# A change to a kernel

A Trainium2 kernel in Tile for eight cores. Each change is traced through the code before it is run; then its result is given, and at the end why.

## The inputs

From the reference program:

~~~python
kernel_name = 'mk_macaron_d2_jaxref_r8_421d48'
~~~

The reference program's inputs, by name, type and shape, before any split over the cores:

~~~text
L0_attn_hidden_states: bfloat16 [4, 512, 256]
L0_attn_q_w: bfloat16 [256, 256]
L0_attn_q_b: bfloat16 [256]
L0_attn_k_w: bfloat16 [256, 256]
L0_attn_k_b: bfloat16 [256]
L0_attn_v_w: bfloat16 [256, 256]
L0_attn_v_b: bfloat16 [256]
L0_attn_o_w: bfloat16 [256, 256]
L0_attn_o_b: bfloat16 [256]
L0_ffn_router_w: bfloat16 [32, 256]
L0_ffn_gate_w: bfloat16 [32, 96, 256]
L0_ffn_up_w: bfloat16 [32, 96, 256]
L0_ffn_down_w: bfloat16 [32, 256, 96]
L1_attn_D_param: bfloat16 [256]
L1_attn_log_dt: bfloat16 [256]
L1_attn_A_real_log: bfloat16 [256, 8]
L1_attn_A_imag: bfloat16 [256, 8]
L1_attn_C_re: bfloat16 [256, 8]
L1_attn_C_im: bfloat16 [256, 8]
L1_ffn_gate_w: bfloat16 [8, 256]
L1_ffn_shared_wg: bfloat16 [352, 256]
L1_ffn_shared_wu: bfloat16 [352, 256]
L1_ffn_shared_wd: bfloat16 [256, 352]
L1_ffn_exp_wg: bfloat16 [8, 176, 256]
L1_ffn_exp_wu: bfloat16 [8, 176, 256]
L1_ffn_exp_wd: bfloat16 [8, 256, 176]
~~~

## The kernel

This version passes the check below.

~~~python
import numpy as np
import ml_dtypes
from concourse import mybir
from concourse.masks import make_identity
AX = ("core_a", "core_b", "hbm")
BF = mybir.dt.bfloat16
HF = mybir.dt.float16
F32 = mybir.dt.float32
ACT = mybir.ActivationFunctionType
OP = mybir.AluOpType
GROUPS = [list(range(8))]
def input_shard_spec():
    return {
        "L0_attn_hidden_states": (None, AX, None),
        "L0_attn_q_w": (AX, None),
        "L0_attn_k_w": (AX, None),
        "L0_attn_v_w": (AX, None),
        "L0_attn_o_w": (AX, None),
        "L0_ffn_gate_w": (AX, None, None),
        "L0_ffn_up_w": (AX, None, None),
        "L0_ffn_down_w": (AX, None, None),
        "L1_ffn_shared_wg": (AX, None),
        "L1_ffn_shared_wu": (AX, None),
        "L1_ffn_shared_wd": (None, AX),
        "L1_ffn_exp_wg": (AX, None, None),
        "L1_ffn_exp_wu": (AX, None, None),
        "L1_ffn_exp_wd": (AX, None, None),
    }
def kernel(tc, ins, outs):
    from contextlib import ExitStack
    with ExitStack() as es:
        build(tc, ins, outs, es)
class Op:
    def __init__(self, eng, cost, fn, lat, table, takes, bias):
        self.eng, self.cost, self.fn, self.lat = eng, cost, fn, lat
        self.table, self.takes, self.bias = table, takes, bias
        self.deps, self.users = [], []
        self.path = 0.0
        self.locks = None
        self.end = None
class Slots:
    def __init__(self, n):
        self.free = [0.0] * n
class Plan:
    LAT = {"PE": 0.2, "ACT": 0.19, "DVE": 0.13, "POOL": 0.1, "DQ": 0.35, "SP": 0.0, "IN": 0.0}
    def __init__(self):
        self.ops = []
        self.writers, self.readers = {}, {}
        self.slot_users = {}
        self.bias = 0.0
    def op(self, eng, cost, fn=None, r=(), w=(), table=None, takes=None, after=(), lat=None, bias=None):
        o = Op(eng, cost, fn, self.LAT[eng] if lat is None else lat, table, takes, self.bias if bias is None else bias)
        deps = set(after)
        for k in r:
            deps.update(self.writers.get(k, ()))
        for k in w:
            deps.update(self.writers.get(k, ()))
            deps.update(self.readers.get(k, ()))
        for k in r:
            self.readers.setdefault(k, []).append(o)
        for k in w:
            self.writers[k] = [o]
            self.readers[k] = []
        for k in (*r, *w):
            if k in self.slot_users:
                self.slot_users[k].append(o)
        if takes is not None:
            self.slot_users[takes[1]] = [o]
        o.deps = list(deps)
        for d in deps:
            d.users.append(o)
        self.ops.append(o)
        return o
    def schedule(self):
        for o in reversed(self.ops):
            o.path = o.cost + max((u.path + o.lat for u in o.users), default=0.0)
        for o in self.ops:
            o.prio = o.path + o.bias
        left = {o: len(o.deps) for o in self.ops}
        avail = [o for o in self.ops if not o.deps]
        free = {}
        table, lock = None, None
        held = {k: list(v) for k, v in self.slot_users.items()}
        holder = {}
        order = []
        while avail:
            best = None
            per = {}
            for o in avail:
                t = 0.0
                for d in o.deps:
                    t = max(t, d.end + (d.lat if d.eng != o.eng or o.eng not in ("PE", "DQ") else 0.0))
                if o.takes is not None:
                    f = min(o.takes[0].free)
                    if f == float("inf"):
                        continue
                    t = max(t, f)
                if lock is not None and o.table == "silu":
                    continue
                ready = t
                if o.table is not None and o.table != table:
                    ready = t - 1.283
                st = max(free.get(o.eng, 0.0), ready)
                per.setdefault(o.eng, []).append((st, t, o))
            for e, c in per.items():
                t0 = min(x[0] for x in c)
                win = 0.12 if e != "PE" else 0.06
                st, t, o = max((x for x in c if x[0] <= t0 + (0.3 if x[2].prio > 2000 else win)), key=lambda x: x[2].prio)
                if best is None or st < best[0]:
                    best = (st, t, o)
            assert best is not None, "the plan holds every slot"
            st, t, o = best
            avail.remove(o)
            if o.table is not None:
                if o.table != table:
                    st += 1.283
                    table = o.table
                st = max(st, t)
            if o.locks is not None:
                lock = o.locks or None
            o.start = st
            o.end = st + o.cost
            free[o.eng] = o.end
            if o.takes is not None:
                slots, key = o.takes
                i = slots.free.index(min(slots.free))
                slots.free[i] = float("inf")
                holder[key] = (slots, i)
            for key in list(holder):
                h = held[key]
                if o in h:
                    h.remove(o)
                    if not h:
                        slots, i = holder.pop(key)
                        slots.free[i] = max(u.end + u.lat for u in self.slot_users[key])
            order.append(o)
            for u in o.users:
                left[u] -= 1
                if not left[u]:
                    avail.append(u)
        assert len(order) == len(self.ops)
        order.sort(key=lambda o: o.start)
        return order
class Buf:
    def __init__(self, make):
        self.make, self.tile = (make, None) if callable(make) else (None, make)
    def __getitem__(self, i):
        if self.tile is None:
            self.tile = self.make()
        return self.tile[i]
def build(tc, ins, outs, es):
    nc = tc.nc
    V, S, P, T, SY = nc.vector, nc.scalar, nc.gpsimd, nc.tensor, nc.sync
    es.enter_context(tc.manual_schedule())
    const = es.enter_context(tc.sbuf_pool(name="const", bufs=1))
    work = es.enter_context(tc.sbuf_pool(name="work", bufs=6))
    pg_pool = es.enter_context(tc.psum_pool(name="pg", bufs=2))
    pu_pool = es.enter_context(tc.psum_pool(name="pu", bufs=2))
    px_pool = es.enter_context(tc.psum_pool(name="px", bufs=1))
    pm_pool = es.enter_context(tc.psum_pool(name="pm", bufs=2))
    slots = {"pg": Slots(2), "pu": Slots(2), "pm": Slots(2), "sg": Slots(6), "h1": Slots(6), "h": Slots(6)}
    pools = {"pg": pg_pool, "pu": pu_pool, "pm": pm_pool, "sg": work, "h1": work, "h": work}
    plan = Plan()
    plan.bias = 5000.0
    op = plan.op
    uid = [0]
    def st(shape, dt, name=None):
        uid[0] += 1
        return Buf(const.tile(list(shape), dt, name=f"{name or 't'}_{uid[0]}"))
    def rot(kind, shape, dt):
        b = Buf(lambda: pools[kind].tile(list(shape), dt, name=kind))
        return b, (slots[kind], b)
    gn = st([128, 3, 256], BF, "gn")
    un = st([128, 3, 256], BF, "un")
    xin = st([128, 2, 256], BF, "xin")
    dn = st([128, 2, 4, 96], BF, "dn")
    rn = st([40, 256], BF, "rn")
    sel = st([128, 8, 128], HF, "sel")
    an = st([128, 256], BF, "an")
    bias = st([128, 4, 256], BF, "bias")
    gn1 = st([128, 2, 2, 256], BF, "gn1")
    dn1 = st([128, 2, 220], BF, "dn1")
    cst = st([128, 38], BF, "cst")
    sv = st([128, 2, 2], BF, "sv")
    sm = st([128, 4, 2, 8], BF, "sm")
    sel_np = (np.arange(32)[:, None] == (np.arange(1024) // 32)[None, :]).astype(np.float16)
    sel_d = nc.inline_tensor(sel_np, name="sel")
    cst_np = np.zeros((128, 38), np.float32)
    pp = np.arange(128)
    cst_np[:, 0:32] = (pp[:, None] % 32 // 16 == np.arange(32)[None, :] // 16)
    cst_np[:, 32:34] = (pp[:, None] % 32 // 16 == np.arange(2)[None, :])
    cst_np[:, 34:38] = (pp[:, None] // 32 == np.arange(4)[None, :])
    cst_d = nc.inline_tensor(cst_np.astype(ml_dtypes.bfloat16), name="cst")
    gsr = ins["L0_ffn_gate_w"][:, :, :].flatten_outer_dims().rearrange("(p c) h -> p c h", p=128)
    usr = ins["L0_ffn_up_w"][:, :, :].flatten_outer_dims().rearrange("(p c) h -> p c h", p=128)
    SY.dma_start(out=gn[:], in_=gsr)
    S.dma_start(out=un[:], in_=usr)
    SY.dma_start(out=xin[:], in_=ins["L0_attn_hidden_states"][:, :, :].flatten_outer_dims().rearrange("(s p) h -> p s h", s=2))
    SY.dma_start(out=rn[0:32, :], in_=ins["L0_ffn_router_w"][:, :])
    SY.dma_start(out=rn[32:40, :], in_=ins["L1_ffn_gate_w"][:, :])
    SY.dma_start(out=dn[:, 0], in_=ins["L0_ffn_down_w"][:, 0:128, :].rearrange("e h i -> h e i"))
    SY.dma_start(out=dn[:, 1], in_=ins["L0_ffn_down_w"][:, 128:256, :].rearrange("e h i -> h e i"))
    idb_t = st([128, 128], BF, "idb")
    make_identity(nc, idb_t[:])
    idb = idb_t[:]
    idh = st([128, 128], HF, "idh")
    V.tensor_copy(out=idh[:], in_=idb)
    warm = st([128, 1], F32, "warm")
    V.memset(warm[:], 0.0)
    S.activation(out=warm[:], in_=warm[:], func=ACT.Silu)
    V.memset(sel[:].rearrange("p r c -> p (r c)"), 0.0)
    SY.dma_start(out=sel[0:32].rearrange("p r c -> p (r c)"), in_=sel_d[:, :])
    negh = st([128, 1], F32, "negh")
    P.memset(negh[:], -0.5)
    idc = st([128, 128], BF, "idc")
    V.tensor_scalar(out=idc[:], in0=idb, scalar1=1.0 / 64, scalar2=None, op0=OP.mult)
    wpad = []
    for s in range(2):
        wq = st([128, 128], HF, "wpad")
        P.memset(wq[:], 0.0)
        wpad.append(wq)
    onesrow = st([128, 128], BF, "onesrow")
    P.memset(onesrow[:], 0.0)
    P.memset(onesrow[0:1, :], 1.0)
    smallrow = st([128, 128], BF, "smallrow")
    P.memset(smallrow[:], 0.0)
    P.memset(smallrow[0:1, :], 1.0 / 64)
    P.memset(bias[:], 0.0)
    vxs, bds = [], []
    for s in range(2):
        vx = st([128, 2, 8, 34], BF, "vx")
        for b in range(2):
            V.memset(vx[:, b].rearrange("p g c -> p (g c)"), 0.0)
            V.memset(vx[64 * b:64 * b + 64, b, :, 32:34], 1.0)
        vxs.append(vx)
        bd = st([128, 4, 4, 34], BF, "bd")
        bds.append(bd)
    convb = st([128, 2, 448], HF, "convb")
    P.memset(convb[:, :, 0:192], 0.0)
    for j, nm in enumerate(("q", "k", "v", "o")):
        SY.dma_start(out=an[32 * j:32 * j + 32, :], in_=ins[f"L0_attn_{nm}_w"][:, :])
    for j, nm in enumerate(("q", "k", "v", "o")):
        SY.dma_start(out=bias[0:1, j, :], in_=ins[f"L0_attn_{nm}_b"][:].unsqueeze(0))
    SY.dma_start(out=cst[:], in_=cst_d[:, :])
    for j, nm in enumerate(("g", "u")):
        ew = ins[f"L1_ffn_exp_w{nm}"]
        SY.dma_start(out=gn1[:, j, 0, :], in_=ew[0, 0:128, :])
        SY.dma_start(out=gn1[0:48, j, 1, :], in_=ew[0, 128:176, :])
        SY.dma_start(out=gn1[48:92, j, 1, :], in_=ins[f"L1_ffn_shared_w{nm}"][:, :])
    SY.dma_start(out=dn1[:, :, 0:176], in_=ins["L1_ffn_exp_wd"][0].rearrange("(k p) i -> p k i", p=128))
    SY.dma_start(out=dn1[:, :, 176:220], in_=ins["L1_ffn_shared_wd"][:, :].rearrange("(k p) i -> p k i", p=128))
    SY.dma_start(out=sv[:, 0, :], in_=ins["L1_attn_log_dt"][:].rearrange("(k p) -> p k", p=128))
    SY.dma_start(out=sv[:, 1, :], in_=ins["L1_attn_D_param"][:].rearrange("(k p) -> p k", p=128))
    for j, nm in enumerate(("A_real_log", "A_imag", "C_re", "C_im")):
        SY.dma_start(out=sm[:, j], in_=ins[f"L1_attn_{nm}"][:, :].rearrange("(k p) n -> p k n", p=128))
    for i, (key, at) in enumerate((("gn", 11.6), ("x", 12.1), ("rn", 12.6), ("dn", 13.4), ("sel", 14.6), ("an", 18.0),
                                   ("bias", 21.5), ("cst", 22.5), ("gn1", 27.4), ("dn1", 29.7), ("sm", 33.0))):
        plan.writers[key] = [op("IN", 0.0, lat=at, bias=1000.0 - i)]
    qw = st([128, 2, 256], BF, "qw")
    g1p = st([128, 2, 2, 14, 128], BF, "g1p")
    gu_all = [st([128, 8, 2, 2, 128], BF, "gu_all") for b in range(3)]
    d_all = [st([128, 8, 256], BF, "d_all") for b in range(3)]
    a_all = st([128, 8, 2, 128], BF, "a_all")
    g1_all = st([128, 8, 2, 2, 220], BF, "g1_all")
    d1_all = st([128, 13, 256], BF, "d1_all")
    d1_last = st([96, 256], BF, "d1_last")
    kvas = [st([128, 8, 136], BF, "kva") for s in range(2)]
    evs = [st([128, 8, 256], BF, "ev") for s in range(2)]
    gu_s = [st([128, 2, 2, 128], BF, "gu_s") for b in range(3)]
    d_s = [st([128, 256], BF, "d_s") for b in range(3)]
    a_s = st([128, 2, 128], BF, "a_s")
    g1_s = st([128, 2, 2, 220], BF, "g1_s")
    d1_t = st([128, 2, 256], BF, "d1_t")
    d1_s = st([16, 14, 256], BF, "d1_s")
    rT = st([128, 2, 40], BF, "rT")
    everything = [*gu_all, *d_all, a_all, g1_all, d1_all, d1_last, *kvas, *evs]
    cc = es.enter_context(tc.collective(replica_groups=GROUPS, shared_outs=[t[:] for t in everything], sems=len(everything) + 2))
    sems = list(cc.sems)
    last_send = [None]
    last_dq = []
    def send(key, src_keys, full, out, src, us, pat="R p f -> S p R f", in_order=True, part=None):
        sem = sems.pop(0)
        def go():
            inc = cc.remote_dma_broadcast_einops(out, src() if callable(src) else src, remote_sem=sem, repeat=pat)
            cc.wait_inc(sem, inc, acquire=[full[:] if part is None else part])
        t = op("POOL", 0.06, go, r=src_keys, lat=0.45, after=[last_send[0]] if in_order and last_send[0] else [])
        last_send[0] = t
        q = op("DQ", us, None, w=[key], after=[t, *last_dq])
        last_dq[:] = [q]
        return q
    def transpose_send(kind, key, parts, width, eng, dst, dst_key, cost, dt=BF, pes=0.06):
        shape, fill, src_keys = parts
        b, takes = rot(kind, shape, dt)
        op("PE", pes * width, lambda: fill(b), r=src_keys, w=[b], takes=takes)
        f = V.tensor_copy if eng == "DVE" else S.copy
        op(eng, cost, lambda: f(out=dst, in_=b[:]), r=[b], w=[dst_key])
    def fill_gu(c):
        def f(b):
            for j, src in enumerate((gn, un)):
                for k in range(2):
                    T.transpose(b[:][:, j, k, :], src[:, c, 128 * k:128 * k + 128], idb)
        return f
    def fill_d(c):
        def f(b):
            for k in range(2):
                T.transpose(b[:][:, k, :], dn[:, k].rearrange("p e (i b) -> p b (e i)", b=3)[:, c], idb)
        return f
    for c in range(3):
        transpose_send("pg", None, ([128, 2, 2, 128], fill_gu(c), ["gn"]), 4, "DVE", gu_s[c][:], f"gu_s{c}", 0.331, pes=0.12)
        send(f"gu{c}", [f"gu_s{c}"], gu_all[c], gu_all[c][:].rearrange("p r a k c -> p r (a k c)"), gu_s[c][:].rearrange("p a k c -> p (a k c)"), 2.913)
        transpose_send("pu", None, ([128, 2, 128], fill_d(c), ["dn"]), 2, "ACT", d_s[c][:].rearrange("p (k h) -> p k h", k=2), f"d_s{c}", 0.264, pes=0.12)
        send(f"d{c}", [f"d_s{c}"], d_all[c], d_all[c][:], d_s[c][:], 1.456)
    def fill_r(b):
        for k in range(2):
            T.transpose(b[:][:, k, :], rn[:, 128 * k:128 * k + 128], idb[0:40, 0:40])
    plan.bias = 4000.0
    transpose_send("pm", None, ([128, 2, 40], fill_r, ["rn"]), 2, "DVE", rT[:], "rT", 0.106)
    def fill_a(b):
        for k in range(2):
            T.transpose(b[:][:, k, :], an[:, 128 * k:128 * k + 128], idb)
    transpose_send("pm", None, ([128, 2, 128], fill_a, ["an"]), 2, "ACT", a_s[:], "a_s", 0.264)
    send("a", ["a_s"], a_all, a_all[:].rearrange("p r k c -> p r (k c)"), a_s[:].rearrange("p k c -> p (k c)"), 1.456)
    op("POOL", 0.55, lambda: P.tensor_copy(out=qw[:].rearrange("p k (r c) -> p k r c", r=8), in_=a_all[:, :, :, 0:32].rearrange("p r k c -> p k r c")), r=["a"], w=["qw"])
    plan.bias = 950.0
    def fill_g1(j):
        def f(b):
            for k in range(2):
                T.transpose(b[:][:, k, 0:128], gn1[:, j, 0, 128 * k:128 * k + 128], idb)
                T.transpose(b[:][:, k, 128:220], gn1[0:92, j, 1, 128 * k:128 * k + 128], idb[0:92, 0:92])
        return f
    for j in range(2):
        transpose_send("pm", None, ([128, 2, 220], fill_g1(j), ["gn1"]), 4, "ACT", g1_s[:, j], f"g1_s{j}", 0.418)
    send("g1", ["g1_s0", "g1_s1"], g1_all, g1_all[:].rearrange("p r a k c -> p r (a k c)"), g1_s[:].rearrange("p a k c -> p (a k c)"), 5.006)
    b_d1, tk = rot("pm", [128, 2, 256], BF)
    def fill_d1():
        for k in range(2):
            T.transpose(b_d1[:][:, 0, 128 * k:128 * k + 128], dn1[:, k, 0:128], idb)
            T.transpose(b_d1[:][0:92, 1, 128 * k:128 * k + 128], dn1[:, k, 128:220], idb)
    def copy_d1():
        S.copy(out=d1_t[:, 0, :], in_=b_d1[:][:, 0, :])
        S.copy(out=d1_t[0:92, 1, :], in_=b_d1[:][0:92, 1, :])
    def dma_d1():
        for b in range(14):
            m = 16 if b < 13 else 12
            q = 16 * (b % 8)
            SY.dma_start(out=d1_s[0:m, b, :], in_=d1_t[q:q + m, b // 8, :])
    op("PE", 0.25, fill_d1, r=["dn1"], w=[b_d1], takes=tk)
    op("ACT", 0.53, copy_d1, r=[b_d1], w=["d1_t"])
    op("SP", 7.0, dma_d1, r=["d1_t"], w=["d1_s"], lat=6.0)
    def arrange(j, k, b0, b1):
        def f():
            P.tensor_copy(
                out=g1p[:, j, k, b0:b1, :].rearrange("p b (r c) -> p b r c", r=8),
                in_=g1_all[:, :, j, k, 16 * b0:16 * b1].rearrange("p r (b c) -> p b r c", b=b1 - b0))
        return f
    def arrange_last(j, k):
        def f():
            P.tensor_copy(out=g1p[:, j, k, 13, 0:96].rearrange("p (r c) -> p r c", r=8), in_=g1_all[:, :, j, k, 208:220])
        return f
    def send_d1(after):
        last_send[0] = after
        send("d1", ["d1_s"], d1_all, d1_all[:].rearrange("p b h -> p (b h)"), d1_s[:, 0:13, :].rearrange("p b h -> p (b h)"), 2.367, pat="R p f -> S (R p) f")
        send("d1l", ["d1_s"], d1_last, d1_last[:], d1_s[0:12, 13, :], 0.137, pat="R p f -> S (R p) f")
    def arrange_all(after):
        for b0, b1 in ((11, 13), (0, 4), (4, 8), (8, 11)):
            for j in range(2):
                for k in range(2):
                    op("POOL", 0.06 + 0.125 * (b1 - b0), arrange(j, k, b0, b1), r=["g1"], after=[after], w=[("g1p", j, k, b0)])
                    if b0 == 11:
                        op("POOL", 0.2, arrange_last(j, k), r=["g1"], after=[after], w=[("g1p", j, k, 13)])
    smf, svf = st((128, 4, 2, 8), F32), st((128, 2, 2), F32)
    dt_, ar, re, er = st((128, 2), F32), st((128, 2, 8), F32), st((128, 2, 8), F32), st((128, 2, 8), F32)
    ang, rnd, cs, z = (st((128, 2, 2, 8), F32) for _ in range(4))
    nr, t1, t2, c1, c2, mr, mi, q1, q2, inv = (st((128, 2, 8), F32) for _ in range(10))
    wr, wi, taps = st((128, 4, 2, 8), F32), st((128, 4, 2, 8), F32), st((128, 4, 2), F32)
    diag = st([128, 4, 2, 128], HF, "diag")
    MAGIC = 12582912.0
    PI = 3.1415925
    dtb = dt_[:].unsqueeze(2).to_broadcast([128, 2, 8])
    def tt(o, a, b, f):
        P.tensor_tensor(out=o, in0=a, in1=b, op=f)
    def ts(o, a, s1, s2, f0, f1):
        P.tensor_scalar(out=o, in0=a, scalar1=s1, scalar2=s2, op0=f0, op1=f1)
    def pool(cost, *fs, r=(), w=(), after=()):
        def go():
            for f in fs:
                f()
        return op("POOL", cost, go, r=["tapq", *r], w=["tapq", *w], after=after)
    op("POOL", 0.35, lambda: (P.tensor_copy(out=smf[:], in_=sm[:]), P.tensor_copy(out=svf[:], in_=sv[:])), r=["sm"], w=["smf"])
    def exps_a():
        S.activation(out=dt_[:], in_=svf[:, 0, :], func=ACT.Exp)
        S.activation(out=ar[:], in_=smf[:, 0], func=ACT.Exp)
    def exps_b():
        S.activation(out=er[:], in_=re[:], func=ACT.Exp, scale=-1.0)
    ai, cr, ci = smf[:, 1], smf[:, 2], smf[:, 3]
    def cmul(orr, oi, a_r, a_i, b_r, b_i):
        pool(0.55, lambda: tt(t1[:], a_r, b_r, OP.mult), lambda: tt(t2[:], a_i, b_i, OP.mult))
        pool(0.55, lambda: tt(orr, t1[:], t2[:], OP.subtract), lambda: tt(t1[:], a_r, b_i, OP.mult))
        pool(0.55, lambda: tt(t2[:], a_i, b_r, OP.mult), lambda: tt(oi, t1[:], t2[:], OP.add))
    def tap_ops(after):
        plan.bias = 0.0
        pool(0.5, lambda: tt(ang[:, 1], smf[:, 1], dtb, OP.mult),
             lambda: ts(ang[:, 0], ang[:, 1], float(np.pi / 2), 0.0, OP.add, OP.add), r=["exps_a"], after=[after])
        pool(0.5, lambda: ts(rnd[:], ang[:], float(1 / (2 * np.pi)), MAGIC, OP.mult, OP.add),
             lambda: ts(rnd[:], rnd[:], -MAGIC, float(-2 * np.pi), OP.add, OP.mult))
        pool(0.6, lambda: tt(ang[:], ang[:], rnd[:], OP.add), lambda: ts(ang[:], ang[:], PI, -PI, OP.min, OP.max))
        op("ACT", 0.12, lambda: S.activation(out=cs[:], in_=ang[:], func=ACT.Sin), r=["tapq"], w=["sin"], table="silu")
        pool(0.5, lambda: tt(z[:], cs[:], er[:].unsqueeze(1).to_broadcast([128, 2, 2, 8]), OP.mult),
             lambda: ts(nr[:], z[:, 0], -1.0, 0.0, OP.add, OP.add), r=["sin", "exps_b"])
        cmul(c1[:], c2[:], cr, ci, nr[:], z[:, 1])
        pool(0.4, lambda: ts(mr[:], ar[:], -1.0, 0.0, OP.mult, OP.add), lambda: ts(mi[:], ai, -1.0, 0.0, OP.mult, OP.add))
        cmul(q1[:], q2[:], c1[:], c2[:], mr[:], mi[:])
        pool(0.6, lambda: tt(t1[:], ar[:], ar[:], OP.mult), lambda: tt(t2[:], ai, ai, OP.mult), lambda: tt(t1[:], t1[:], t2[:], OP.add))
        op("DVE", 0.17, lambda: V.reciprocal(out=inv[:], in_=t1[:]), r=["tapq"], w=["inv"])
        pool(0.4, lambda: tt(wr[:, 0], q1[:], inv[:], OP.mult), lambda: tt(wi[:, 0], q2[:], inv[:], OP.mult), r=["inv"])
        for j in range(3):
            cmul(wr[:, j + 1], wi[:, j + 1], wr[:, j], wi[:, j], z[:, 0], z[:, 1])
        def total():
            V.tensor_reduce(out=taps[:], in_=wr[:], axis=mybir.AxisListType.X, op=OP.add)
            V.tensor_scalar(out=taps[:], in0=taps[:], scalar1=2.0 / 64, scalar2=None, op0=OP.mult)
            V.scalar_tensor_tensor(out=taps[:, 0, :], in0=svf[:, 1, :], scalar=1.0 / 64, in1=taps[:, 0, :], op0=OP.mult, op1=OP.add)
        op("DVE", 0.6, total, r=["tapq"], w=["taps"])
        for j in range(4):
            for k in range(2):
                def mk(j=j, k=k):
                    P.tensor_scalar(out=diag[:, j, k, :], in0=idh[:], scalar1=taps[:, j, k:k + 1], scalar2=0.0, op0=OP.mult, op1=OP.add)
                op("POOL", 0.34, mk, r=["taps"], w=[("diag", j, k)])
        plan.bias = chain_bias(1)
    phase = [0]
    stats = [None, None]
    normed = [None, None]
    def chain_bias(s):
        return 3000.0 - 500.0 * s
    xp = [Buf(px_pool.tile([128, 256], F32, name=f"xp{s}")) for s in range(2)]
    x = [(xin[:, 0, :], "x", 1.0), (xin[:, 1, :], "x", 1.0)]
    def accumulate(s, lhsT, rhs, start=False):
        T.matmul(xp[s][:], lhsT=lhsT, rhs=rhs, start=start, stop=True, skip_group_check=True)
    def residual(s):
        x[s] = (xp[s][:], xp[s], 1.0 / 64)
    def layernorm_T(s, dst, dst_key, eng="ACT"):
        xa, xk, scale = x[s]
        s6, mv, ve, rs = st([128, 6], F32), st([128, 2], F32), st([128, 1], F32), st([128, 1], F32)
        xn = st([128, 256], HF, "xn")
        op("DVE", 0.335, lambda: V.bn_stats(out=s6[:], in_=xa), r=[xk], w=[s6])
        op("DVE", 0.075, lambda: V.bn_aggr(out=mv[:], in_=s6[:]), r=[s6], w=[mv])
        op("DVE", 0.069, lambda: V.tensor_scalar(out=ve[:], in0=mv[:, 1:2], scalar1=1e-5 * scale * scale, scalar2=None, op0=OP.add), r=[mv], w=[ve])
        stats[s] = op("POOL", 0.505, lambda: P.tensor_tensor(out=rs[:], in0=ve[:], in1=negh[:], op=OP.pow), r=[ve], w=[rs])
        normed[s] = op("DVE", 0.323 if xk == "x" else 0.45, lambda: V.tensor_scalar(out=xn[:], in0=xa, scalar1=mv[:, 0:1], scalar2=rs[:], op0=OP.subtract, op1=OP.mult), r=[xk, mv, rs], w=[xn])
        b, takes = rot("pm", [128, 2, 128], HF)
        def tr():
            for k in range(2):
                T.transpose(b[:][:, k, :], xn[:, 128 * k:128 * k + 128], idh[:])
        op("PE", 0.13, tr, r=[xn], w=[b], takes=takes)
        if eng == "ACT":
            op("ACT", 0.264, lambda: S.copy(out=dst, in_=b[:]), r=[b], w=[dst_key])
        else:
            normed[s] = op("DVE", 0.2, lambda: V.tensor_copy(out=dst, in_=b[:]), r=[b], w=[dst_key])
    def norm(s, eng="ACT"):
        xT = st([128, 2, 128], HF, "xT")
        layernorm_T(s, xT[:], xT, eng)
        return xT
    def router(xT, n0, n):
        b, takes = rot("pm", [128, n], F32)
        def mm():
            for k in range(2):
                T.matmul(b[:], lhsT=xT[:, k, :], rhs=rT[:, k, n0:n0 + n], start=k == 0, stop=k == 1)
        op("PE", 0.06, mm, r=[xT, "rT"], w=[b], takes=takes)
        l = st([128, n], F32, "l")
        op("DVE", 0.09, lambda: V.tensor_copy(out=l[:], in_=b[:]), r=[b], w=[l])
        return l
    def route0(s, xT):
        pl = router(xT, 0, 32)
        m8, nb, sm_ = st([128, 8], F32), st([128, 1], F32), st([128, 1], F32)
        th, dd, ee, em = (st([128, 32], F32) for _ in range(4))
        op("DVE", 0.1, lambda: V.max(out=m8[:], in_=pl[:]), r=[pl], w=[m8])
        op("DVE", 0.07, lambda: V.tensor_scalar(out=nb[:], in0=m8[:, 0:1], scalar1=-0.5, scalar2=None, op0=OP.mult), r=[m8], w=[nb])
        op("ACT", 0.171, lambda: S.activation(out=th[:], in_=pl[:], func=ACT.Tanh, bias=nb[:], scale=0.5), r=[pl, nb], w=[th])
        op("DVE", 0.085, lambda: V.tensor_scalar(out=dd[:], in0=th[:], scalar1=-1.0, scalar2=1.0, op0=OP.mult, op1=OP.add), r=[th], w=[dd])
        op("DVE", 0.269, lambda: V.reciprocal(out=dd[:], in_=dd[:]), r=[dd], w=[dd])
        op("DVE", 0.102, lambda: V.scalar_tensor_tensor(out=ee[:], in0=th[:], scalar=1.0, in1=dd[:], op0=OP.add, op1=OP.mult), r=[th, dd], w=[ee])
        op("DVE", 0.163, lambda: V.scalar_tensor_tensor(out=em[:], in0=pl[:], scalar=m8[:, 3:4], in1=ee[:], op0=OP.is_ge, op1=OP.mult, accum_out=sm_[:]), r=[pl, m8, ee], w=[em])
        op("DVE", 0.075, lambda: V.reciprocal(out=sm_[:], in_=sm_[:]), r=[em], w=[sm_])
        w = wpad[s]
        op("DVE", 0.146, lambda: V.tensor_scalar(out=w[:, 0:32], in0=em[:], scalar1=sm_[:], scalar2=None, op0=OP.mult), r=[em, sm_], w=[w])
        b, takes = rot("pm", [128, 128], HF)
        wT = st([128, 128], HF, "wT")
        op("PE", 0.06, lambda: T.transpose(b[:], w[:], idh[:]), r=[w], w=[b], takes=takes)
        op("DVE", 0.131, lambda: V.tensor_copy(out=wT[:], in_=b[:]), r=[b], w=[wT])
        wb = st([128, 8, 128], HF, "wb")
        for hf in range(2):
            def half(hf=hf):
                pw, takes = rot("pm", [128, 4, 128], F32)
                def mm():
                    for r in range(4):
                        T.matmul(pw[:][:, r, :], lhsT=sel[:, 4 * hf + r, :], rhs=wT[:], start=True, stop=True)
                op("PE", 0.25, mm, r=[wT, "sel"], w=[pw], takes=takes)
                op("ACT", 0.478, lambda: S.copy(out=wb[:, 4 * hf:4 * hf + 4, :], in_=pw[:]), r=[pw], w=[(wb, hf)])
            half()
        return wb
    def ffn0(s):
        xT = norm(s)
        plan.bias = 1500.0 - 100.0 * s
        wb = route0(s, xT)
        plan.bias = 1000.0 - 100.0 * phase[0]
        for g in range(6):
            def group(g=g, b=g // 2, hf=g % 2):
                pg, tg = rot("pg", [128, 4, 128], F32)
                pu, tu = rot("pu", [128, 4, 128], F32)
                sg, ts_ = rot("sg", [128, 4, 128], HF)
                h1, t1_ = rot("h1", [128, 4, 128], HF)
                h, th_ = rot("h", [128, 4, 128], HF)
                def mm(pd, j):
                    def f():
                        for r in range(4):
                            for k in range(2):
                                T.matmul(pd[:][:, r, :], lhsT=gu_all[b][:, 4 * hf + r, j, k, :], rhs=xT[:, k, :], start=k == 0, stop=k == 1)
                    return f
                def down():
                    for r in range(4):
                        accumulate(s, h[:][:, r, :], d_all[b][:, 4 * hf + r, :])
                op("PE", 0.53, mm(pg, 0), r=[xT, f"gu{b}"], w=[pg], takes=tg)
                op("ACT", 0.478, lambda: S.activation(out=sg[:], in_=pg[:], func=ACT.Silu), r=[pg], w=[sg], takes=ts_, table="silu")
                op("PE", 0.53, mm(pu, 1), r=[xT, f"gu{b}"], w=[pu], takes=tu)
                op("DVE", 0.602, lambda: V.scalar_tensor_tensor(out=h1[:], in0=sg[:], scalar=1.0 / 128, in1=pu[:], op0=OP.mult, op1=OP.mult), r=[sg, pu], w=[h1], takes=t1_)
                op("DVE", 0.335, lambda: V.tensor_tensor(out=h[:], in0=h1[:], in1=wb[:, 4 * hf:4 * hf + 4, :], op=OP.mult), r=[h1, (wb, hf)], w=[h], takes=th_)
                op("PE", 0.53, down, r=[h, f"d{b}"], w=[xp[s]])
            group()
        plan.bias = chain_bias(s)
        residual(s)
    def ffn1(s, last=False):
        xT = norm(s)
        plan.bias = 1500.0 - 100.0 * s
        pl = router(xT, 32, 8)
        m8, sm_, th, em = st([128, 8], F32), st([128, 1], F32), st([128, 8], F32), st([128, 8], F32)
        w = st([128, 8, 16], HF, "w1")
        wb = st([128, 128], HF, "wb1")
        op("DVE", 0.08, lambda: V.max(out=m8[:], in_=pl[:]), r=[pl], w=[m8])
        op("ACT", 0.12, lambda: S.activation(out=th[:], in_=pl[:], func=ACT.Tanh, scale=0.5), r=[pl], w=[th])
        op("DVE", 0.07, lambda: V.tensor_scalar(out=th[:], in0=th[:], scalar1=1.0, scalar2=None, op0=OP.add), r=[th], w=[th])
        op("DVE", 0.14, lambda: V.scalar_tensor_tensor(out=em[:], in0=pl[:], scalar=m8[:, 1:2], in1=th[:], op0=OP.is_ge, op1=OP.mult, accum_out=sm_[:]), r=[pl, m8, th], w=[em])
        op("DVE", 0.07, lambda: V.tensor_scalar(out=sm_[:], in0=sm_[:], scalar1=2e-20, scalar2=None, op0=OP.add), r=[em], w=[sm_])
        op("DVE", 0.075, lambda: V.reciprocal(out=sm_[:], in_=sm_[:]), r=[sm_], w=[sm_])
        op("DVE", 0.2, lambda: V.tensor_scalar(out=w[:], in0=em[:].unsqueeze(2).to_broadcast([128, 8, 16]), scalar1=sm_[:], scalar2=2.5, op0=OP.mult, op1=OP.mult), r=[em, sm_], w=[w])
        pw, takes = rot("pm", [128, 128], HF)
        op("PE", 0.06, lambda: T.transpose(pw[:], w[:].rearrange("p e c -> p (e c)"), idh[:]), r=[w], w=[pw], takes=takes)
        op("DVE", 0.131, lambda: V.tensor_copy(out=wb[:], in_=pw[:]), r=[pw], w=[wb])
        plan.bias = 1000.0 - 100.0 * phase[0]
        for b0, nb in ((11, 3), (0, 4), (4, 4), (8, 3)):
            def group(b0=b0, nb=nb):
                pg, tg = rot("pg", [128, 4, 128], F32)
                pu, tu = rot("pu", [128, 4, 128], F32)
                sg, ts_ = rot("sg", [128, 4, 128], HF)
                h1, t1_ = rot("h1", [128, 4, 128], HF)
                parts = [(128, 0, nb)] if b0 != 11 else [(128, 0, 2), (96, 2, 3)]
                def mm(pd, j):
                    def f():
                        for c in range(nb):
                            b = b0 + c
                            m = 16 if b < 13 else 12
                            for k in range(2):
                                T.matmul(pd[:][0:8 * m, c, :], lhsT=g1p[:, j, k, b, 0:8 * m], rhs=xT[:, k, :], start=k == 0, stop=k == 1)
                    return f
                def silu():
                    for np_, c0, c1_ in parts:
                        S.activation(out=sg[:][0:np_, c0:c1_, :], in_=pg[:][0:np_, c0:c1_, :], func=ACT.Silu)
                def mul():
                    for np_, c0, c1_ in parts:
                        V.scalar_tensor_tensor(out=h1[:][0:np_, c0:c1_, :], in0=sg[:][0:np_, c0:c1_, :], scalar=1.0 / 128, in1=pu[:][0:np_, c0:c1_, :], op0=OP.mult, op1=OP.mult)
                keys = lambda j: [("g1p", j, k, b0) for k in range(2)] + ([("g1p", j, k, 13) for k in range(2)] if b0 == 11 else [])
                op("PE", 0.133 * nb, mm(pg, 0), r=[xT, *keys(0)], w=[pg], takes=tg)
                op("ACT", 0.06 + 0.105 * nb, silu, r=[pg], w=[sg], takes=ts_, table="silu")
                op("PE", 0.133 * nb, mm(pu, 1), r=[xT, *keys(1)], w=[pu], takes=tu)
                op("DVE", 0.07 + 0.133 * nb, mul, r=[sg, pu], w=[h1], takes=t1_)
                if b0 != 11:
                    h, th_ = rot("h", [128, 4, 128], HF)
                    op("DVE", 0.07 + 0.067 * nb, lambda: V.tensor_tensor(out=h[:][:, 0:nb, :], in0=h1[:][:, 0:nb, :], in1=wb[:].unsqueeze(1).to_broadcast([128, nb, 128]), op=OP.mult), r=[h1, wb], w=[h], takes=th_)
                else:
                    h = h1
                def down():
                    for c in range(nb):
                        b = b0 + c
                        if b < 13:
                            accumulate(s, h[:][:, c, :], d1_all[:, b, :])
                        else:
                            accumulate(s, h[:][0:96, c, :], d1_last[:])
                op("PE", 0.133 * nb, down, r=[h, "d1", "d1l"], w=[xp[s]])
            group()
        plan.bias = chain_bias(s)
        residual(s)
    def attn(s):
        xT = norm(s, "DVE")
        op("ACT", 0.1, lambda: S.activation(out=warm[:], in_=warm[:], func=ACT.Exp), w=["warm"], table="exp", after=[normed[s]]).locks = "exp"
        vx = vxs[s]
        pk, tk = rot("pm", [128, 256], F32)
        pq, tq = rot("pm", [128, 2, 256], F32)
        def k_bias():
            T.matmul(pk[:], lhsT=onesrow[:], rhs=bias[:, 1, :], start=True, stop=False)
        def k_mm():
            for k in range(2):
                T.matmul(pk[:], lhsT=xT[:, k, :], rhs=a_all[:, :, k, 32:64], start=False, stop=k == 1)
        def v_mm():
            T.matmul(pq[:][:, 1, :], lhsT=onesrow[:], rhs=bias[:, 2, :], start=True, stop=False)
            for k in range(2):
                T.matmul(pq[:][:, 1, :], lhsT=xT[:, k, :], rhs=a_all[:, :, k, 64:96], start=False, stop=k == 1)
        def q_mm():
            for m in range(2):
                o = pq[:][:, 0, 128 * m:128 * m + 128]
                T.matmul(o, lhsT=bias[:, 0, 128 * m:128 * m + 128], rhs=onesrow[:], start=True, stop=False)
                for k in range(2):
                    T.matmul(o, lhsT=qw[:, k, 128 * m:128 * m + 128], rhs=xT[:, k, :], start=False, stop=k == 1)
        ek, kt, eq = st([128, 256], BF, "ek"), st([128, 256], BF, "kt"), st([128, 256], BF, "eq")
        qt = st([128, 2, 128], BF, "qt")
        op("PE", 0.15, k_bias, r=["bias"], w=[pk], takes=tk, after=[stats[s]])
        op("PE", 0.3, k_mm, r=[xT, "a"], w=[pk])
        def exps():
            S.activation(out=ek[:], in_=pk[:], func=ACT.Exp)
        def v_fin():
            for b in range(2):
                sl = slice(64 * b, 64 * b + 64)
                S.copy(out=vx[sl, b, :, 0:32], in_=pq[:][sl, 1, :].rearrange("p (g c) -> p g c", g=8))
        def exps_q():
            S.activation(out=eq[:], in_=pq[:][:, 0, :], func=ACT.Exp)
            (exps_b if s else exps_a)()
        op("ACT", 0.264, exps, r=[pk], w=[ek], table="exp")
        op("PE", 0.4, v_mm, r=[xT, "a", "bias"], w=[pq, (pq, 1)], takes=tq)
        op("PE", 0.4, q_mm, r=[xT, "qw", "bias", pq], w=[(pq, 0)], after=[])
        ov = op("ACT", 0.53, v_fin, r=[(pq, 1), pq], w=[vx])
        op("ACT", 0.264 + (0.1 if s else 0.2), exps_q, r=[pq, (pq, 0), "smf"] + (["re"] if s else []), w=[eq, "exps_b" if s else "exps_a"], table="exp").locks = ""
        if s == 0:
            op("POOL", 0.17, lambda: tt(re[:], ar[:], dtb, OP.mult), r=["exps_a"], w=["re"])
        def kfin():
            V.tensor_scalar(out=ek[:], in0=ek[:], scalar1=1.0, scalar2=None, op0=OP.min)
            V.scalar_tensor_tensor(out=kt[:], in0=pk[:], scalar=0.0, in1=ek[:], op0=OP.max, op1=OP.add)
        def qfin():
            V.tensor_scalar(out=eq[:], in0=eq[:], scalar1=1.0, scalar2=None, op0=OP.min)
            V.scalar_tensor_tensor(out=qt[:].rearrange("p m t -> p (m t)"), in0=pq[:][:, 0, :], scalar=0.0, in1=eq[:], op0=OP.max, op1=OP.add)
        op("DVE", 0.6, kfin, r=[ek, pk], w=[kt])
        op("DVE", 0.6, qfin, r=[eq, pq, (pq, 0)], w=[qt])
        kvp = st([128, 4, 34], BF, "kvp")
        pkv, tkv = rot("pm", [128, 4, 34], F32)
        def kv_mm():
            for b in range(2):
                for m in range(2):
                    for g in range(4):
                        T.matmul(pkv[:][32 * g:32 * g + 32, 2 * b + m, :], lhsT=kt[:, 128 * m + 32 * g:128 * m + 32 * g + 32], rhs=vx[:, b, 4 * m + g, :], start=True, stop=True)
        op("PE", 0.25, kv_mm, r=[kt, vx], w=[pkv], takes=tkv)
        op("DVE", 0.21, lambda: V.tensor_tensor(out=kvp[:], in0=pkv[:], in1=cst[:, 0:34].unsqueeze(1).to_broadcast([128, 4, 34]), op=OP.mult), r=[pkv, "cst"], w=[kvp])
        kva = kvas[s]
        send(kva, [kvp], kva, kva[:], kvp[:].rearrange("p a c -> p (a c)"), 0.751, in_order=False)
        if s == 0:
            plan.bias = 700.0
            send_d1(last_send[0])
            plan.bias = chain_bias(s)
        else:
            plan.bias = 700.0
            arrange_all(last_send[0])
            tap_ops(last_send[0])
        ps, tps = rot("pu", [128, 4, 34], F32)
        bd = bds[s]
        def total():
            for r in range(8):
                T.matmul(ps[:].rearrange("p a c -> p (a c)"), lhsT=idb, rhs=kva[:, r, :], start=r == 0, stop=r == 7)
        def spread():
            V.tensor_tensor(
                out=bd[:], in0=ps[:].unsqueeze(2).to_broadcast([128, 4, 4, 34]),
                in1=cst[:, 34:38].unsqueeze(1).unsqueeze(3).to_broadcast([128, 4, 4, 34]), op=OP.mult)
        op("PE", 0.55, total, r=[kva], w=[ps], takes=tps)
        op("DVE", 0.64, spread, r=[ps, "cst"], w=[bd])
        pn, tpn = rot("pm", [128, 2, 4, 34], F32)
        rz = st([128, 8, 2], F32)
        at = st([128, 2, 128], BF, "at")
        atT = st([128, 2, 128], BF, "atT")
        def numer():
            for m in range(2):
                for b in range(2):
                    T.matmul(pn[:][64 * b:64 * b + 64, m].rearrange("p g c -> p (g c)"), lhsT=qt[:, m, 64 * b:64 * b + 64], rhs=bd[:, 2 * b + m].rearrange("p g c -> p (g c)"), start=True, stop=True)
        op("PE", 0.15, numer, r=[qt, bd], w=[pn], takes=tpn)
        op("DVE", 0.081, lambda: V.tensor_scalar(out=rz[:], in0=pn[:][:, :, :, 32:34].rearrange("p m g c -> p (m g) c"), scalar1=1e-6, scalar2=64.0, op0=OP.add, op1=OP.mult), r=[pn], w=[rz])
        op("DVE", 0.169, lambda: V.reciprocal(out=rz[:], in_=rz[:]), r=[rz], w=[rz])
        op("DVE", 0.335, lambda: V.tensor_tensor(
            out=at[:].rearrange("p m (g h e) -> p (m g) h e", g=4, h=2),
            in0=pn[:][:, :, :, 0:32].rearrange("p m g (h e) -> p (m g) h e", h=2),
            in1=rz[:].unsqueeze(3).to_broadcast([128, 8, 2, 16]), op=OP.mult), r=[pn, rz], w=[at])
        pt, tpt = rot("pm", [128, 2, 128], BF)
        def tr():
            for m in range(2):
                T.transpose(pt[:][:, m, :], at[:, m, :], idb)
        op("PE", 0.13, tr, r=[at], w=[pt], takes=tpt)
        op("ACT", 0.264, lambda: S.copy(out=atT[:], in_=pt[:]), r=[pt], w=[atT])
        def out_bias():
            accumulate(s, smallrow[:], bias[:, 3, :])
        def out_mm():
            for m in range(2):
                accumulate(s, atT[:, m, :], a_all[:, :, m, 96:128])
        op("PE", 0.15, out_bias, r=["bias", at], w=[xp[s]])
        op("PE", 0.3, out_mm, r=[atT, "a"], w=[xp[s]])
        residual(s)
    def conv(s):
        layernorm_T(s, convb[:, :, 192 + 128 * s:320 + 128 * s], ("convb", s))
        nj = 2 + 2 * s
        def mm():
            for k in range(2):
                for j in range(nj):
                    o = 192 + 128 * s - 64 * j
                    T.matmul(xp[s][:, 128 * k:128 * k + 128], lhsT=convb[:, k, o:o + 128], rhs=diag[:, j, k, :], start=False, stop=True, skip_group_check=True)
        op("PE", 0.133 * nj, mm, r=[("convb", q) for q in range(s + 1)] + [("diag", j, k) for j in range(nj) for k in range(2)], w=[xp[s]])
        residual(s)
    def gather(s):
        ev = evs[s]
        xo = st([128, 256], BF, "xo")
        op("DVE", 0.335, lambda: V.tensor_scalar(out=xo[:], in0=xp[s][:], scalar1=64.0, scalar2=None, op0=OP.mult), r=[xp[s]], w=[xo])
        for b in range(2):
            def half(b=b):
                sl = slice(64 * b, 64 * b + 64)
                send((ev, b), [xo], ev, ev[sl], xo[sl, :], 0.728, in_order=False, part=ev[sl])
                op("SP", 0.5, lambda: SY.dma_start(out=outs[0][2 * s + b].rearrange("(r s) h -> s r h", r=8), in_=ev[sl]), r=[(ev, b)], lat=3.0)
            half()
    plan.bias = 4000.0
    for s in range(2):
        op("PE", 0.12, lambda s=s: accumulate(s, idc[:], xin[:, s, :], True), r=["x"], w=[xp[s]])
    gens = (ffn0, attn, ffn0, ffn1, conv, lambda s: ffn1(s, True), gather)
    for i, layer in enumerate(gens):
        for s in range(2):
            plan.bias = chain_bias(s)
            phase[0] = 2 * i + s
            layer(s)
    def keep_clock(gap):
        kind = next((k for k in ("pg", "pu", "pm") if held[k] < 2), None)
        if kind is None:
            return
        t = pools[kind].tile([128, 4, 128], F32, name=kind)
        for i in range(int(0.55 * gap / 0.06)):
            T.matmul(t[:, i % 4, :], lhsT=idb, rhs=idb, start=True, stop=True)
    order = plan.schedule()
    held = {"pg": 0, "pu": 0, "pm": 0}
    kinds = {id(v): k for k, v in slots.items()}
    left, bufs_of = {}, {}
    for key, users in plan.slot_users.items():
        left[key] = len(users)
        for o in users:
            bufs_of.setdefault(o, []).append(key)
    busy = 11.3
    for o in order:
        if o.eng == "PE":
            if o.start - busy > 0.6:
                keep_clock(o.start - busy)
            busy = o.end
        if o.takes is not None and kinds[id(o.takes[0])] in held:
            held[kinds[id(o.takes[0])]] += 1
            o.takes[1].kind = kinds[id(o.takes[0])]
        if o.fn is not None:
            o.fn()
        for key in bufs_of.get(o, ()):
            left[key] -= 1
            if not left[key] and getattr(key, "kind", None):
                held[key.kind] -= 1
~~~

## The check

Each version is built for the chip and then run in the instruction-level simulator with its race detector on. The run must end, and the outputs must be finite and agree with the reference within bounds. A version can fail by a data race, a semaphore race, a deadlock, NaN or inf, wrong values, a read of memory that it has not written, or a refusal by the build. The simulator fills memory that was never written with NaN and refuses most reads of bytes that still belong to an earlier tile. Tile gives a tile its slot at its first write; tiles of one tag take their slots in the order in which the code first writes them, while other ready work may be reordered; a deadlock over slots is found when the kernel is built. The race detector takes semaphore waits and drains, with what follows from them, as order. Queue order serves between TensorE's matmuls and transposes, except in the row-tile case below; on another engine it does not order a compute instruction's write after an earlier compute instruction's read, whatever the distance. It also counts as data races, when nothing orders them, two engines on one PSUM bank and 32-partition quadrant, reads included; two matmuls from different row tiles of one tiling mode into one bank and quadrant; and two Pool instructions in which different Q7 cores both read or both write the same 16 partitions, the cores being counted from each operand's start partition. A wait on an engine's compute instruction covers its earlier compute instructions. Most reads of SBUF or PSUM bytes last written under another tensor's name are refused, padding included.

## Change 1, to the kernel above

~~~diff
--- before.py
+++ after.py
@@ -108,7 +108,7 @@
                 st, t, o = max((x for x in c if x[0] <= t0 + (0.3 if x[2].prio > 2000 else win)), key=lambda x: x[2].prio)
                 if best is None or st < best[0]:
                     best = (st, t, o)
-            assert best is not None, "the plan holds every slot"
+            assert best is not None, [(o.eng, o.fn.__name__ if o.fn else "", o.fn.__code__.co_firstlineno if o.fn else 0, o.table, o.takes[0].free if o.takes else 0, lock) for o in avail]
             st, t, o = best
             avail.remove(o)
             if o.table is not None:
@@ -158,7 +158,7 @@
     pu_pool = es.enter_context(tc.psum_pool(name="pu", bufs=2))
     px_pool = es.enter_context(tc.psum_pool(name="px", bufs=1))
     pm_pool = es.enter_context(tc.psum_pool(name="pm", bufs=2))
-    slots = {"pg": Slots(2), "pu": Slots(2), "pm": Slots(2), "sg": Slots(6), "h1": Slots(6), "h": Slots(6)}
+    slots = {"pg": Slots(2), "pu": Slots(2), "pm": Slots(2), "sg": Slots(8), "h1": Slots(8), "h": Slots(12)}
     pools = {"pg": pg_pool, "pu": pu_pool, "pm": pm_pool, "sg": work, "h1": work, "h": work}
     plan = Plan()
     plan.bias = 5000.0
@@ -168,7 +168,7 @@
         uid[0] += 1
         return Buf(const.tile(list(shape), dt, name=f"{name or 't'}_{uid[0]}"))
     def rot(kind, shape, dt):
-        b = Buf(lambda: pools[kind].tile(list(shape), dt, name=kind))
+        b = Buf(lambda: pools[kind].tile(list(shape), dt, name=kind, **({"bufs": len(slots[kind].free)} if pools[kind] is work else {})))
         return b, (slots[kind], b)
     gn = st([128, 3, 256], BF, "gn")
     un = st([128, 3, 256], BF, "un")
@@ -193,13 +193,13 @@
     cst_d = nc.inline_tensor(cst_np.astype(ml_dtypes.bfloat16), name="cst")
     gsr = ins["L0_ffn_gate_w"][:, :, :].flatten_outer_dims().rearrange("(p c) h -> p c h", p=128)
     usr = ins["L0_ffn_up_w"][:, :, :].flatten_outer_dims().rearrange("(p c) h -> p c h", p=128)
-    SY.dma_start(out=gn[:], in_=gsr)
-    S.dma_start(out=un[:], in_=usr)
+    SY.dma_start(out=gn[:, 0], in_=gsr[:, 0])
+    S.dma_start(out=un[:, 0], in_=usr[:, 0])
     SY.dma_start(out=xin[:], in_=ins["L0_attn_hidden_states"][:, :, :].flatten_outer_dims().rearrange("(s p) h -> p s h", s=2))
+    S.dma_start(out=gn[:, 1:3], in_=gsr[:, 1:3])
+    S.dma_start(out=un[:, 1:3], in_=usr[:, 1:3])
     SY.dma_start(out=rn[0:32, :], in_=ins["L0_ffn_router_w"][:, :])
     SY.dma_start(out=rn[32:40, :], in_=ins["L1_ffn_gate_w"][:, :])
-    SY.dma_start(out=dn[:, 0], in_=ins["L0_ffn_down_w"][:, 0:128, :].rearrange("e h i -> h e i"))
-    SY.dma_start(out=dn[:, 1], in_=ins["L0_ffn_down_w"][:, 128:256, :].rearrange("e h i -> h e i"))
     idb_t = st([128, 128], BF, "idb")
     make_identity(nc, idb_t[:])
     idb = idb_t[:]
@@ -209,7 +209,6 @@
     V.memset(warm[:], 0.0)
     S.activation(out=warm[:], in_=warm[:], func=ACT.Silu)
     V.memset(sel[:].rearrange("p r c -> p (r c)"), 0.0)
-    SY.dma_start(out=sel[0:32].rearrange("p r c -> p (r c)"), in_=sel_d[:, :])
     negh = st([128, 1], F32, "negh")
     P.memset(negh[:], -0.5)
     idc = st([128, 128], BF, "idc")
@@ -237,23 +236,27 @@
         bds.append(bd)
     convb = st([128, 2, 448], HF, "convb")
     P.memset(convb[:, :, 0:192], 0.0)
-    for j, nm in enumerate(("q", "k", "v", "o")):
-        SY.dma_start(out=an[32 * j:32 * j + 32, :], in_=ins[f"L0_attn_{nm}_w"][:, :])
-    for j, nm in enumerate(("q", "k", "v", "o")):
-        SY.dma_start(out=bias[0:1, j, :], in_=ins[f"L0_attn_{nm}_b"][:].unsqueeze(0))
-    SY.dma_start(out=cst[:], in_=cst_d[:, :])
-    for j, nm in enumerate(("g", "u")):
-        ew = ins[f"L1_ffn_exp_w{nm}"]
-        SY.dma_start(out=gn1[:, j, 0, :], in_=ew[0, 0:128, :])
-        SY.dma_start(out=gn1[0:48, j, 1, :], in_=ew[0, 128:176, :])
-        SY.dma_start(out=gn1[48:92, j, 1, :], in_=ins[f"L1_ffn_shared_w{nm}"][:, :])
-    SY.dma_start(out=dn1[:, :, 0:176], in_=ins["L1_ffn_exp_wd"][0].rearrange("(k p) i -> p k i", p=128))
-    SY.dma_start(out=dn1[:, :, 176:220], in_=ins["L1_ffn_shared_wd"][:, :].rearrange("(k p) i -> p k i", p=128))
-    SY.dma_start(out=sv[:, 0, :], in_=ins["L1_attn_log_dt"][:].rearrange("(k p) -> p k", p=128))
-    SY.dma_start(out=sv[:, 1, :], in_=ins["L1_attn_D_param"][:].rearrange("(k p) -> p k", p=128))
-    for j, nm in enumerate(("A_real_log", "A_imag", "C_re", "C_im")):
-        SY.dma_start(out=sm[:, j], in_=ins[f"L1_attn_{nm}"][:, :].rearrange("(k p) n -> p k n", p=128))
-    for i, (key, at) in enumerate((("gn", 11.6), ("x", 12.1), ("rn", 12.6), ("dn", 13.4), ("sel", 14.6), ("an", 18.0),
+    def load_rest():
+        SY.dma_start(out=dn[:, 0], in_=ins["L0_ffn_down_w"][:, 0:128, :].rearrange("e h i -> h e i"))
+        SY.dma_start(out=dn[:, 1], in_=ins["L0_ffn_down_w"][:, 128:256, :].rearrange("e h i -> h e i"))
+        SY.dma_start(out=sel[0:32].rearrange("p r c -> p (r c)"), in_=sel_d[:, :])
+        for j, nm in enumerate(("q", "k", "v", "o")):
+            SY.dma_start(out=an[32 * j:32 * j + 32, :], in_=ins[f"L0_attn_{nm}_w"][:, :])
+        for j, nm in enumerate(("q", "k", "v", "o")):
+            SY.dma_start(out=bias[0:1, j, :], in_=ins[f"L0_attn_{nm}_b"][:].unsqueeze(0))
+        SY.dma_start(out=cst[:], in_=cst_d[:, :])
+        for j, nm in enumerate(("g", "u")):
+            ew = ins[f"L1_ffn_exp_w{nm}"]
+            SY.dma_start(out=gn1[:, j, 0, :], in_=ew[0, 0:128, :])
+            SY.dma_start(out=gn1[0:48, j, 1, :], in_=ew[0, 128:176, :])
+            SY.dma_start(out=gn1[48:92, j, 1, :], in_=ins[f"L1_ffn_shared_w{nm}"][:, :])
+        SY.dma_start(out=dn1[:, :, 0:176], in_=ins["L1_ffn_exp_wd"][0].rearrange("(k p) i -> p k i", p=128))
+        SY.dma_start(out=dn1[:, :, 176:220], in_=ins["L1_ffn_shared_wd"][:, :].rearrange("(k p) i -> p k i", p=128))
+        SY.dma_start(out=sv[:, 0, :], in_=ins["L1_attn_log_dt"][:].rearrange("(k p) -> p k", p=128))
+        SY.dma_start(out=sv[:, 1, :], in_=ins["L1_attn_D_param"][:].rearrange("(k p) -> p k", p=128))
+        for j, nm in enumerate(("A_real_log", "A_imag", "C_re", "C_im")):
+            SY.dma_start(out=sm[:, j], in_=ins[f"L1_attn_{nm}"][:, :].rearrange("(k p) n -> p k n", p=128))
+    for i, (key, at) in enumerate((("gn0", 11.0), ("x", 11.6), ("gn", 12.4), ("rn", 12.8), ("sel", 17.4), ("an", 18.0),
                                    ("bias", 21.5), ("cst", 22.5), ("gn1", 27.4), ("dn1", 29.7), ("sm", 33.0))):
         plan.writers[key] = [op("IN", 0.0, lat=at, bias=1000.0 - i)]
     qw = st([128, 2, 256], BF, "qw")
@@ -305,11 +308,21 @@
             for k in range(2):
                 T.transpose(b[:][:, k, :], dn[:, k].rearrange("p e (i b) -> p b (e i)", b=3)[:, c], idb)
         return f
-    for c in range(3):
-        transpose_send("pg", None, ([128, 2, 2, 128], fill_gu(c), ["gn"]), 4, "DVE", gu_s[c][:], f"gu_s{c}", 0.331, pes=0.12)
+    def gu(c):
+        transpose_send("pg", None, ([128, 2, 2, 128], fill_gu(c), ["gn" if c else "gn0"]), 4, "DVE", gu_s[c][:], f"gu_s{c}", 0.331, pes=0.12)
         send(f"gu{c}", [f"gu_s{c}"], gu_all[c], gu_all[c][:].rearrange("p r a k c -> p r (a k c)"), gu_s[c][:].rearrange("p a k c -> p (a k c)"), 2.913)
-        transpose_send("pu", None, ([128, 2, 128], fill_d(c), ["dn"]), 2, "ACT", d_s[c][:].rearrange("p (k h) -> p k h", k=2), f"d_s{c}", 0.264, pes=0.12)
+    def dw(c):
+        transpose_send("pm", None, ([128, 2, 128], fill_d(c), ["dn"]), 2, "ACT", d_s[c][:].rearrange("p (k h) -> p k h", k=2), f"d_s{c}", 0.264, pes=0.12)
         send(f"d{c}", [f"d_s{c}"], d_all[c], d_all[c][:], d_s[c][:], 1.456)
+    gu(0)
+    op("DVE", 0.06, lambda: V.memset(dn[:, :, 0, 0:1], 0.0), r=["gu_s0"], w=["dn_go"])
+    ld = op("SP", 1.0, load_rest, r=["dn_go"])
+    last_dq[:] = [op("DQ", 1.1, None, w=["dn"], after=[ld, *last_dq], lat=1.0)]
+    gu(1)
+    dw(0)
+    gu(2)
+    dw(1)
+    dw(2)
     def fill_r(b):
         for k in range(2):
             T.transpose(b[:][:, k, :], rn[:, 128 * k:128 * k + 128], idb[0:40, 0:40])
~~~

### Trace

1. Hunks in order.
 - The assert message in `schedule` becomes a list.
 - `slots` for tags `sg`, `h1`, `h` grow from 6, 6, 6 to 8, 8, 12.
 - `rot` passes `bufs` to `work` tiles.
 - The `gn` and `un` loads split into chunk 0 and chunks 1:3, the latter on the ScalarE queue.
 - The loads of `dn`, `sel`, `an`, `bias`, `cst`, `gn1`, `dn1`, `sv`, `sm` move into `load_rest`.
 - The IN keys gain `gn0` and lose `dn`; some times move.
 - `gu(c)` and `dw(c)` replace the loop; the `dw` tile moves from `pu` to `pm`.
 - A VectorE memset of `dn[:, :, 0, 0:1]`, an SP op and a DQ op `dn` are added. The send order becomes gu0, gu1, d0, gu2, d1, d2.

2. The assert. The list is built only when `best is None`. It reads `o.fn.__name__` behind a test for `o.fn`, and `o.takes[0].free` behind a test. It has no effect on a plan that completes.

3. Space. Each `work` tile is [128, 4, 128] fp16, 4·128·2 = 1024 bytes per partition. Before: 18 tiles, 18 KiB; after: 8+8+12 = 28 KiB. Does it still fit? The large constants are `gu_all` 24576, `d_all` 12288, `g1_all` 14080, `g1p` 14336, `evs` 8192, `d1_s` 7168, `d1_all` 6656, `kvas` 4352, `a_all` 4096, about 94 KiB. Loads, staging, the remaining constants and per-layer tiles, with four `wb` of 2048 among them, add some 70 KiB. The sum with `work` stays near 191 KiB. The Trainium skill's SBUF page gives about 208 KiB usable, so the margin is far wider than 5 KiB.

4. `bufs` per tile. `len(slots[kind].free)` is 8, 8 or 12 at every call, because `schedule` replaces entries and never changes the length. All `work` tiles of one name have one shape and one count, and the plan's count matches the pool's. PSUM pools get no keyword, so their 2+2+2 slots and the two `xp` tiles still make eight banks.

5. Split loads. `gn[:, 0]` is [128, 256] against `gsr[:, 0]`, [128, 256]; `gn[:, 1:3]` is [128, 2, 256] against the same slice. Together chunks 0, 1, 2 are covered in `gn` and `un`. `fill_gu(0)` reads `src[:, 0, ...]`, `fill_gu(1)` and `fill_gu(2)` read chunks 1 and 2. All four DMAs are emitted before any plan op, so Tile sees each writer before each reader and attaches the wait. The two queues write disjoint bytes.

6. Deferred loads: is any reader emitted before `load_rest`? Emission follows `order.sort(key=lambda o: o.start)`. For chunk 0: `gn0` at 11.0, PE 0.12·4 = 0.48 plus 0.2, DVE 0.331 plus 0.13, memset 0.06 plus 0.13. Allowing for a competing op on PE or DVE, `load_rest` starts near 12.4 to 13. The readers carry keys: `fill_a` reads `an` at 18.0 or later, the `sel` matmuls at 17.4 or later, `bias` 21.5, `cst` 22.5, `gn1` 27.4, `dn1` 29.7, `sm` 33.0 (also for `sv`, through `svf`). `k_bias`, `v_mm`, `q_mm` and `out_bias` name `bias`; `spread` and the `kvp` product name `cst`. `rn` and `xin` stayed outside `load_rest`. No reader sorts first.

7. `dn` itself. `fill_d` reads key `dn`, whose writer is now the DQ op with `after=[ld, *last_dq]`. It therefore sorts after `ld`, and the DMAs stand earlier in the code. The DQ op has `fn` None, so the real order comes from Tile's write-then-read tracking on `dn`. That holds for d0, d1 and d2 alike.

8. The memset. `V.memset(dn[:, :, 0, 0:1], 0.0)` writes a [128, 2, 1] bf16 piece in SBUF, legal on VectorE. The following DMA of `dn[:, 0]` and of `dn[:, 1]` overlaps it, so Tile makes the SP queue wait on the memset; both zeros are then overwritten. Could the zero land last and spoil weights? Only if the memset were emitted after the DMA, and `ld` reads `dn_go`, which the memset writes. Values survive.

9. Memsets on moved destinations: `sel` is zeroed on VectorE, `bias` on GpSimd, both emitted before the plan starts. The later DMAs still overlap them as write after write, and Tile orders those. `sel` partitions 32 to 127 keep their zeros, against `wT`.

10. Semaphores. `sems=len(everything) + 2`; `everything` holds 3+3+1+1+1+1+2+2 = 14, giving 16. Sends: three gu, three d, a, g1, d1, d1l, two kva, four ev, 16. Each pops its own semaphore, and every core runs the same program, so reordering gu1 ahead of d0 leaves the pairing equal on all cores. `last_send` chains gu0, gu1, d0, gu2, d1, d2, a in trace order.

11. Slot cycles in the plan. `h` tiles are held until `down`, which needs `d{b}`. Could all be held while a `dw` transpose waits for PSUM? Two streams of six groups give 12 `h` tiles, exactly the new count, so the first layer cannot exhaust `h`. The `dw` tile now sits in `pm`, whose holders include norm transposes, router, `wT`, `pw` and `a`, each released after one copy. A `pu` tile waits on `h1` room: an `h1` tile is freed by the product into `h`, which needs `wb` only, and `wb` needs `pm`, not `pu`. No cycle.

12. The table lock and `pm` in `attn`. `pk` and `pq` hold `pm`; `pk` leaves after `kfin`, which needs no second slot. By then `dw` has long run, since `a` is sent after d2 on the ordered chain. `exps_q` for s = 1 waits on `re` from s = 0, whose bias is 500 higher; a reversed order would need stream 1 to overtake. Nothing in the edit pushes that way.

13. Dummy matmuls. `busy = 11.3` with a first PE start about 11.0 gives a negative gap and no filler. `held` is counted as ops are emitted, so fillers take only a slot whose users are already emitted. The `dw` tiles get `kind` `pm`, consistently.

14. Weighing. No certain fault emerged. The riskiest new access is `fill_d` reading `dn` after the deferred load, closed by `after=[ld, *last_dq]` on the `dn` writer and Tile's tracking of the DMA. What remains is a planner or slot stall under the changed times, which steps 11 and 12 make unlikely. The forecast is a pass.

Verdict before the run: it passes the check (chance of passing: 77 in 100).

### Result

The version produced NaN or inf.

~~~text
AssertionError: [('PE', 'f', 526, None, [inf, inf], 'exp'), ('PE', 'f', 526, None, [inf, inf], 'exp'), ('PE', 'f', 526, None, [inf, inf], 'exp'), ('PE', 'f', 526, None, [inf, inf], 'exp'), ('PE', 'f', 526, None, [inf, inf], 'exp'), ('PE', 'f', 526, None, [inf, inf], 'exp'), ('ACT', '<lambda>', 535, 'silu', [32.70500000000001, 37.48200000000001, 38.08400000000001, 41.02600000000003, 46.98100000000008, 31.50700000000001, 26.660000000000004, 28.619000000000007], 'exp'), ('ACT', '<lambda>', 535, 'silu', [32.70500000000001, 37.48200000000001, 38.08400000000001, 41.02600000000003, 46.98100000000008, 31.50700000000001, 26.660000000000004, 28.619000000000007], 'exp'), ('PE', 'total', 673, None, [inf, inf], 'exp'), ('ACT', '<lambda>', 420, 'silu', 0, 'exp')]
~~~

## Trying a fix

The message is the planner's assert, so no kernel ran: `lock` is 'exp'. Two silu ops of `ffn0` (535) and the Sin (420) are barred; six `mm` ops (526) and `total` (673) lack a slot. The available Sin shows that stream 1's kv send was planned, and no ancestor of its `exps_q` is listed, so that op, which clears the lock, was already planned. Only a `warm` op sets 'exp', so one followed it. Nothing orders them: `exps_q` never reads "warm", and a `warm` op's short path gives it low priority. Likely the shifted load times and send order let it be overtaken. A repair must put each lock before its release. Reading "warm" in `exps` and `exps_q` does so for both streams, and holds the second lock until the first is released.

~~~diff
--- before.py
+++ after.py
@@ -635,9 +635,9 @@
             S.activation(out=eq[:], in_=pq[:][:, 0, :], func=ACT.Exp)
             (exps_b if s else exps_a)()
-        op("ACT", 0.264, exps, r=[pk], w=[ek], table="exp")
+        op("ACT", 0.264, exps, r=[pk, "warm"], w=[ek], table="exp")
         op("PE", 0.4, v_mm, r=[xT, "a", "bias"], w=[pq, (pq, 1)], takes=tq)
         op("PE", 0.4, q_mm, r=[xT, "qw", "bias", pq], w=[(pq, 0)], after=[])
         ov = op("ACT", 0.53, v_fin, r=[(pq, 1), pq], w=[vx])
-        op("ACT", 0.264 + (0.1 if s else 0.2), exps_q, r=[pq, (pq, 0), "smf"] + (["re"] if s else []), w=[eq, "exps_b" if s else "exps_a"], table="exp").locks = ""
+        op("ACT", 0.264 + (0.1 if s else 0.2), exps_q, r=[pq, (pq, 0), "smf", "warm"] + (["re"] if s else []), w=[eq, "exps_b" if s else "exps_a"], table="exp").locks = ""
         if s == 0:
             op("POOL", 0.17, lambda: tt(re[:], ar[:], dtb, OP.mult), r=["exps_a"], w=["re"])
~~~

Each `exps_q` now follows its own `warm`, so the last lock event is always a release, and nothing between the two needs a silu result or a `pg` or `pu` slot. No cycle arises, since stream 0's `exps_q` needs nothing of stream 1. Slot counts, space and the sixteen semaphores are unchanged. The risk is the new order of the plan: a `pm` stall, or a fault in the deferred loads that the assert hid. Both look unlikely. Chance of passing: 79 in 100.

The patched version passed the check.

The planner no longer stalls and the outputs passed in the simulator; the patched version was not run on a chip. The patch cures the fault and keeps all of change 1. Clearing the lock needed only the edge into `exps_q`. The reads of "warm" also put `exps` behind it and stream 1's `warm` behind stream 0's `exps_q`, giving up their former freedom of order. Neither edge was run alone, and the likely trigger remains unproven.

## Why change 1 failed

The deciding rule is the code's: `schedule` skips every `"silu"` op while `lock is not None`, and it applies a lock or a release when an op is picked, in whatever order the picks fall. Only a dependency fixes that order. Before the change the plan's timings were the sole protection: evidently `warm` was not picked after stream 1's `exps_q`. The failure came in the planner, so nothing of it reached a chip.

The trace in hindsight. Step 12 went wrong: "The table lock and `pm` in `attn`" asked, about the lock, only whether `exps_q` for s = 1 waits on `re`. It took for granted that the locking op precedes the unlocking one. The printed call gives `after=[normed[s]]` to `warm`, and `exps_q` lists `pq`, `(pq, 0)`, `smf` and `re` but not `warm`, so the missing edge was visible. The patched version adds it.

Step 11 also erred. A `pu` tile does not wait on `h1` room alone: the product needs `sg`, hence a Silu that the lock can forbid for ever, so "No cycle" left out the lock.

Step 14 leaned on steps 11 and 12 to call a planner stall unlikely, so its weighing falls with them.

Step 2 was right that the new assert text has no effect on a plan that completes. It did not ask why the edit prints `lock` and the slot lists, which point at this kind of stall.

To carry over. When a change shifts the times of a greedy planner that has a set/clear lock, check that a dependency edge orders the op that sets it before the op that clears it. Priority and ready times do not guarantee that order.
